# A change to a kernel

A Trainium2 kernel in raw Bass. Each change is traced through the code before it is run; then its result is given, and at the end why.

## The inputs

From the reference program:

~~~python
kernel_name = 'mk_flamingo_gated_d1_seqx_r4_3d1105'
~~~

The reference program's inputs, by name, type and shape:

~~~text
x: float32 [2, 512, 1024]
ctx_4096: float32 [2, 1024, 1024]
g_xattn: float32 [1]
g_ffn: float32 [1]
L0_xattn_x1_scale: float32 [1]
L0_xattn_x1_zp: float32 [1]
L0_xattn_x2_scale: float32 [1]
L0_xattn_x2_zp: float32 [1]
L0_ffn_W_gate: float32 [1024, 8]
L0_ffn_b_gate: float32 [8]
L0_ffn_W_e: float32 [8, 1024, 1024]
L0_ffn_b_e: float32 [8, 1024]
~~~

## The kernel

This version passes the check below. Parts that the changes do not touch are left out, as marked.

~~~python
import concourse.bass as bass
from concourse import mybir
from contextlib import ExitStack
def flamingo_gated_moe(nc, x, ctx_kv, small, W_gate, W_e, b_e, out):
    f32, f32r, bf16, f16 = mybir.dt.float32, mybir.dt.float32r, mybir.dt.bfloat16, mybir.dt.float16
    i32, u32, u8 = mybir.dt.int32, mybir.dt.uint32, mybir.dt.uint8
    ALU, ACT = mybir.AluOpType, mybir.ActivationFunctionType
    AX = mybir.AxisListType
    P = 128
    B, S, D = x.shape
    E = W_e.shape[0]
    KT = D // P
    NT = B * S // P
# ... lines 14 to 20 stand in the diff
    EPS = 1e-5
    WSZ = KT * D
    NCH = 4
    CK = KT // NCH
    CW = WSZ // NCH
    x_t = x.rearrange("b (n p) d -> (b n) p d", p=P)
    out_rows = out.rearrange("b s d -> (b s) d")
    out_t = out.rearrange("b (n p) d -> (b n) p d", p=P)
    ctx_t = ctx_kv.rearrange("b (k p) d -> (b k) p d", p=P)
    w_t = W_e.rearrange("e p k h -> p e k h")
    y_dram = nc.dram_tensor("y_scratch", (NT * P, D), f32, kind="Internal").ap()
    y_t = y_dram.rearrange("(n p) d -> n p d", p=P)
    NQ = 4
    QD = D // NQ
    QP = P // NQ
    y_quarters = y_dram.rearrange("t (q d) -> (t q) d", q=NQ)
    ctx = ExitStack()
    with ctx:
        def sb(name, shape, dt):
            return ctx.enter_context(nc.sbuf_tensor(name, shape, dt))
        def sem(name):
            return ctx.enter_context(nc.semaphore(name))
        KB = 1024
        arena = sb("arena", [P, 200 * KB], u8)
        base = nc.sbuf_base - 200 * KB
        def at(name, shape, dt, off):
            return nc.alloc_sbuf_tensor_at(name, shape, dt, offset=base + off)
        WHI, WLO, STG, YT, GB, RES, BIA = 0, 64 * KB, 128 * KB, 160 * KB, 176 * KB, 184 * KB, 192 * KB
        w_hi = at("w_hi", [P, 2 * WSZ], f32r, WHI)
        w_lo = at("w_lo", [P, 2 * WSZ], f32r, WLO)
        stage = at("stage", [P, KT, D], f32, STG)
        yT_hi = [at(f"yT_hi{q}", [P, KT, P], f32r, YT + 4 * KB * q) for q in range(2)]
        yT_lo = [at(f"yT_lo{q}", [P, KT, P], f32r, YT + 8 * KB + 4 * KB * q) for q in range(2)]
        y_rows = [at(f"y_rows{q}", [P, D], f32, GB + 4 * KB * q) for q in range(2)]
        res = [at(f"res{q}", [P, D], f32, RES + 4 * KB * q) for q in range(2)]
        bias = at("bias", [P, 2 * D], f32, BIA)
        xt = at("xt", [P, NT, D], f32, WHI + 32 * KB)
        q1T = at("q1T", [P, NT, KT, P], bf16, WLO + 16 * KB)
# ... lines 59 to 65 stand in the diff
        u8c = at("u8c", [P, 4, D], u8, RES)
        ident_b = sb("ident_b", [P, P], bf16)
        ident_f = sb("ident_f", [P, P], f32)
        ones_b = at("ones_b", [P, P], bf16, YT + 8 * KB)
        before = at("before", [P, P], bf16, YT + 8 * KB + 256)
        iota_f = at("iota_f", [P, 32], f32, YT + 8 * KB + 512)
        wg = at("wg", [P, KT, E], f32, YT + 10 * KB)
        tri = at("tri", [P, E + 1, E], f32, YT + 10 * KB + 256)
        iota_pe = at("iota_pe", [P, P, E], bf16, WLO + 32 * KB)
# ... lines 75 to 80 stand in the diff
        par = sb("par", [P, 6 + E], f32)
        bg = par[:, 6:6 + E]
        drv = sb("drv", [P, 16], f32)
        INV1, INV2, D1, D2, C1, C1D1, C1D2, C1KDD, C2, TX, TF, R1, R2, V1, V2, V3 = range(16)
# ... lines 85 to 87 left out
        def dv(c):
            return drv[:, c:c + 1]
# ... lines 90 to 93 left out
        lnv = sb("lnv", [P, 2, 6, NT], f32)
        STD, RST, T1, T2, AA, BB = range(6)
        rsum = sb("rsum", [P, NT], f32)
        lg = sb("lg", [P, TPB, E], f32)
        rank = sb("rank", [P, TPB, E], f32)
        sel = sb("sel", [P, NT + 1, E], bf16)
# ... lines 100 to 104 left out
        pL = sb("pL", [P, NT, E], bf16)
# ... lines 106 to 109 left out
        sv = at("sv", [P, 6, NS], f32, RES + 5 * KB)
        tokens = sb("tokens", [P, E * SPE], f32)
        tok_abs = sb("tok_abs", [P, E * SPE], f16)
# ... lines 113 to 122 stand in the diff
        ps = [ctx.enter_context(nc.psum_tensor(f"ps{i}", [P, HB * 512], f32)) for i in range(2)]
        ps_q = ctx.enter_context(nc.psum_tensor("ps_q", [P, KT, P], bf16))
        ps_y = ctx.enter_context(nc.psum_tensor("ps_y", [P, KT, P], f32))
        ps_s = ctx.enter_context(nc.psum_tensor("ps_s", [P, 512], f32))
        ps_c = ps_s[:, NT + NT * E:]
        ps_g = ps_q[:, :, :].rearrange("p k c -> p (k c)").bitcast(f32)
        ps_o = ps_s[:, :].bitcast(bf16).rearrange("p (k c) -> p k c", c=P)
# ... lines 130 to 138 stand in the diff
        s_ctx = [sem(f"ctx_landed{i}") for i in range(CB)]
        s_w = [sem(f"w_landed{c}") for c in range(NCH)]
        s_bias = [sem(f"bias_landed{q}") for q in range(2)]
# ... lines 142 to 164 left out
        s_att = sem("attn_in_psum")
        s_xn = sem("x_new_ready")
        s_rp = sem("rowsums_in_psum")
# ... lines 168 to 175 stand in the diff
        s_lg = sem("logits_read")
        s_sel = sem("selection_ready")
        s_cnt = sem("counts_in_psum")
        s_pos = sem("positions_read")
# ... lines 180 to 185 stand in the diff
        s_idx = sem("indices_ready")
        s_qidx = sem("quarter_indices_ready")
        s_col = sem("columns_ready")
        s_tab = sem("schedule_ready")
        s_hi = sem("w_hi_done")
        s_lo = sem("w_lo_done")
        s_gi = sem("slot_indices_ready")
        s_pp = sem("params_step")
        s_perm = sem("first_rows_in_order")
        s_g = [sem(f"gathered{q}") for q in range(2)]
        s_tp = sem("slot_yT_in_psum")
        s_eh = sem("slot_yT_hi_ready")
        s_el = sem("slot_yT_lo_ready")
        s_mm = sem("slot_matmuls_done")
        s_free = sem("slot_psum_free")
        s_post = sem("slot_result_ready")
        s_sc = sem("slot_scattered")
# ... lines 203 to 228 left out
        def wait_q1(eng, i):
            if i in POOL_Q1:
                eng.wait_ge(s_q1p, POOL_Q1.index(i) + 1)
            else:
                eng.wait_ge(s_q1, DVE_Q1.index(i) + 1)
        def wait_y(eng, i):
            eng.wait_ge(s_y, i + 1)
# ... lines 236 to 243 stand in the diff
            return n_used
        def entry(eng, field, slot, hi, lo=0):
            return eng.value_load(tab[0:1, bass.ds(slot + field, 1)], min_val=lo, max_val=hi)
        def settle(eng):
            eng.sem_inc(s_settled, 1)
        @block.sync
        def _(sp):
# ... lines 251 to 256 left out
            def load_w0(c):
                wait_quantised_ctx(sp, KT + 2 * c + 1)
                sp.dma_start(stage[:, CK * c:CK * (c + 1), :], w_t[:, 0, CK * c:CK * (c + 1), :]).then_inc(s_w[c], 16)
            def load_w1(c):
                sp.wait_ge(s_lo, c + 1)
                sp.dma_start(stage[:, CK * c:CK * (c + 1), :], w_t[:, 1, CK * c:CK * (c + 1), :]).then_inc(s_w[c], 16)
            def load_bias(e):
# ... lines 264 to 272 stand in the diff
            for k in (0, 1):
                load_ctx(k)
# ... lines 275 to 287 left out
            for i in range(2):
                store_y(i)
                load_w1(i)
            for i in range(2, TPB):
# ... lines 292 to 306 stand in the diff
                    settle(sp)
                    sp.wait_ge(s_lo, n * NCH - NCH + c + 1)
                    sp.dma_start(stage[:, CK * c:CK * (c + 1), :],
                                 w_t[:, bass.ds(n, 1), CK * c:CK * (c + 1), :].rearrange("p e k h -> p (e k) h")
                                 ).then_inc(s_w[c], 16)
                sp.wait_ge(s_post, entry(sp, BAS - 1, n, MAX_SLOTS, lo=1))
                settle(sp)
                for q in range(2):
                    with sp.If((n & 1) == q):
                        sp.dma_start(bias[:, q * D:(q + 1) * D],
# ... lines 317 to 322 stand in the diff
            pool.memset(ident_f[:, :], 0.0)
            pool.memset(ones_b[:, :], 1.0)
# ... lines 325 to 355 left out
            def link(ins):
                n_steps[0] += 1
                ins.then_inc(s_pp, 1)
                pool.wait_ge(s_pp, n_steps[0])
# ... lines 360 to 398 left out
            pool.wait_ge(s_att, TPB)
            pool.iota(iota_pe[:, :, :], [[1, P], [0, E]], base=0, channel_multiplier=0,
# ... lines 401 to 448 stand in the diff
            def quantise_ctx(k):
                act.wait_ge(s_ctx[k % CB], 16 * (k // CB + 1))
                if k >= 4:
                    wait_centred_ctx(act, k - 4)
                act.activation(u8c[:, k % 4, :], stage[:, k % CB, :], ACT.Identity, scale=dv(INV2),
                               bias=par[:, 3:4]).then_inc(s_uc, 1)
            def std(which, i, n, count):
                act.wait_ge(s_var[which], count)
                act.activation(lnv[:, which, STD, i:i + n], mv[:, which, i:i + n, 1], ACT.Sqrt,
                               bias=eps[:, :]).then_inc(s_std[which], 1)
            def keep_q1T(i):
                act.wait_ge(s_qt, i + 1)
                act.activation(q1T[:, i, :, :], (ps_o if i in (1, 3, 5) else ps_q)[:, :, :], ACT.Copy).then_inc(s_qe, 1)
            def keep_colsum_hi(b):
                act.wait_ge(s_cp, b + 1)
# ... lines 464 to 473 stand in the diff
                if i in YT_AFTER_GATE:
                    act.wait_ge(s_gate, YT_AFTER_GATE[i] + 1)
                act.activation(yT[YT_HOME[i]][:, :, :], ps_y[:, :, :], ACT.Copy).then_inc(s_ye, 1)
            def split_hi0(c):
# ... lines 478 to 483 stand in the diff
                    wait_q1(act, i - 2)
                act.activation(u8x[:, i % 2, :], xt[:, i, :], ACT.Identity, scale=lnv[:, 0, AA, i:i + 1],
                               bias=lnv[:, 0, BB, i:i + 1]).then_inc(s_xq, 1)
# ... lines 487 to 547 left out
            keep_yT(5)
            std(1, 7, 1, 6)
# ... lines 550 to 593 stand in the diff
        def _(dve):
            n_steps = [0]
            def link(ins):
                n_steps[0] += 1
                ins.then_inc(s_v, 1)
                dve.wait_ge(s_v, n_steps[0])
# ... lines 600 to 660 left out
            def read_rowsums(b):
                dve.wait_ge(s_rp, b + 1)
                dve.tensor_scalar(rsum[:, b * TPB:(b + 1) * TPB], rows_in[b],
                                  dv(C1D2), dv(C1KDD), ALU.mult, ALU.add).then_inc(s_rs, 1)
# ... lines 665 to 683 left out
            def sign(g):
                a, e = GROUPS[g]
                n = e - a
                r = slice(a, e)
                u = lambda t: t[:, 0:n, :]
                link(dve.tensor_scalar(u(flip), sel[:, r, :], -2.0, 1.0, ALU.mult, ALU.add))
                dve.tensor_tensor(sgn[:, r, :], u(flip), tok1[:, r].unsqueeze(2).to_broadcast([P, n, E]), ALU.mult)
                link(dve.scalar_tensor_tensor(u(nback), u(rank), float(TOPK),
                                              back[:, r].unsqueeze(2).to_broadcast([P, n, E]), ALU.is_ge, ALU.mult))
            def positions(g):
                a, e = GROUPS[g]
                r = slice(a, e)
                u = lambda t: t[:, 0:e - a, :]
                dve.wait_ge(s_cnt, g + 1)
                dve.tensor_tensor(u(pos), u(nback), ps_c[:, a * E:e * E].rearrange("p (i e) -> p i e", e=E),
                                  ALU.add).then_inc(s_pos, 1)
                dve.wait_ge(s_pos, g + 1)
                link(dve.tensor_scalar(pH[:, r, :], u(pos), 1.0 / P, -0.498, ALU.mult, ALU.add))
                link(dve.scalar_tensor_tensor(pL[:, r, :], pH[:, r, :], -float(P), u(pos), ALU.mult, ALU.add))
            def slot_matrix(g):
                a, e = GROUPS[g]
                r = slice(a * E, e * E)
                per_slot = lambda t: t[:, a:e, :].rearrange("p i e -> p (i e)").unsqueeze(2).to_broadcast([P, (e - a) * E, SPE])
                link(dve.tensor_tensor(cmp[:, r, :], per_slot(pH),
                                       iota_f[:, 0:SPE].unsqueeze(1).to_broadcast([P, (e - a) * E, SPE]), ALU.is_equal))
                dve.tensor_tensor(R[:, r, :], cmp[:, r, :], per_slot(sgn), ALU.mult).then_inc(s_R, 1)
            def make_onehot(i):
                dve.tensor_tensor(onehot[i][:, :, :], pL[:, i, :].unsqueeze(1).to_broadcast([P, P, E]),
                                  iota_pe[:, :, :], ALU.is_equal).then_inc(s_oh, 1)
# ... lines 713 to 720 stand in the diff
                dve.tensor_tensor(w_lo[:, dst], stage[:, CK * c:CK * (c + 1), :].rearrange("p k h -> p (k h)"),
                                  w_hi[:, dst].bitcast(f32), ALU.subtract).then_inc(s_lo, 1)
# ... lines 723 to 768 left out
            select(0)
            scales(1, 6, 1, 5)
# ... lines 771 to 809 stand in the diff
            ends = base_[:, 1:E].unsqueeze(1).to_broadcast([P, NS, E - 1])
            starts = base_[:, 0:E - 1].unsqueeze(1).to_broadcast([P, NS, E - 1])
            per_expert = lambda a: a.unsqueeze(1).to_broadcast([P, NS, E - 1])
            link(dve.tensor_tensor(sc[:, 0], slot_no, ends, ALU.is_ge))
# ... lines 814 to 868 stand in the diff
            pe.wait_ge(s_const, 1)
            def keep_clock(n, into):
                for _ in range(n):
                    pe.matmul(into, ident_b[:, :], fill[:, :], start=True, stop=True)
# ... lines 873 to 906 left out
            def transpose_y(i):
                wait_y(pe, i)
                if i == 0:
                    pe.wait_ge(s_rs, 1)
# ... lines 911 to 917 stand in the diff
                    pe.wait_ge(s_qe, i + 1)
                    for k in range(KT):
                        last = pe.matmul(rows_in[b][:, i % TPB:i % TPB + 1], q1T[:, i, k, :], ones_b[:, 0:1],
                                         start=(k == 0), stop=(k == KT - 1))
                last.then_inc(s_rp, 1)
            def gate(i):
                if i == 0:
                    pe.wait_ge(s_wg, 16)
# ... lines 926 to 935 stand in the diff
                                     start=(k == 0), stop=(k == KT - 1))
                last.then_inc(s_gate, 1)
            def counts(g):
                first, end = GROUPS[g]
                if end == NT:
                    end = NT + 1
                pe.wait_ge(s_sel, g + 1)
                if g:
                    pe.wait_ge(s_pos, g)
                cols = lambda a: ps_c[:, a * E:end * E].rearrange("p (i e) -> p i e", e=E)
                pe.matmul(cols(first), before[:, :], sel[:, first:end, :], start=True, stop=False)
                for j in range(min(end - 1, NT)):
                    a = max(first, j + 1)
# ... lines 949 to 954 stand in the diff
                    pe.wait_ge(s_oh, i + 1)
                    for e in range(E):
                        last = pe.matmul(ps_i[:, e * SPE:(e + 1) * SPE], onehot[i][:, :, e], R[:, i * E + e, :],
                                         start=False, stop=(i == NT - 1 and e == E - 1))
                if end == NT:
                    last.then_inc(s_idx_ps, 1)
# ... lines 961 to 1028 left out
            attend_after(7)
            attend_quarters(7, 0, 2)
            transpose_y(4)
# ... lines 1032 to 1072 stand in the diff
                    if k % CK == 0:
                        pe.wait_ge(s_lo, expert * NCH + (k // CK + 1))
# ... lines 1075 to 1109 left out
~~~

## The check

Each version is built for the chip and then run in the instruction-level simulator with its race detector on. The run must end, and the outputs must be finite and agree with the reference within bounds. A version can fail by a data race, a semaphore race, a deadlock, NaN or inf, wrong values, a read of memory that it has not written, or a refusal by the build. The simulator fills memory that was never written with NaN and refuses most reads of bytes that still belong to an earlier tile.

## Change 1, to the kernel above

~~~diff
--- before.py
+++ after.py
@@ -14,7 +14,7 @@
     TPB = S // P
     HB = D // 512
     TOPK = 2
-    MAX_SLOTS = (TOPK * NT * P - E) // P + E
+    MAX_SLOTS = (TOPK * NT * P - E) // P + E + 1
     SPE = B * S // P
     NS = MAX_SLOTS + 4
     QMID = 128.0
@@ -59,7 +59,11 @@
         q2 = at("q2", [P, B * KT, D], bf16, WLO + 32 * KB)
         q1 = at("q1", [P, 4, D], bf16, BIA)
         yT = [at(f"yT{q}", [P, KT, P], f32, (YT, YT + 4 * KB, WLO + 40 * KB, WLO + 44 * KB)[q]) for q in range(4)]
-        y = [at(f"y{q}", [P, D], f32, GB + 4 * KB * q) for q in range(2)]
+        NY = 3
+        y = [at(f"y{q}", [P, D], f32, (GB, GB + 4 * KB, RES + 4 * KB)[q]) for q in range(NY)]
+        yE_hi = at("yE_hi", [P, KT, P], f32r, WLO + 56 * KB)
+        yE_lo = at("yE_lo", [P, KT, P], f32r, WLO + 60 * KB)
+        in_order = [at("in_order0", [P, D], f32, WLO + 60 * KB), res[0]]
         CB = KT
         cs = at("cs", [P, B, D], bf16, YT + 12 * KB)
         u8x = at("u8x", [P, 2, D], u8, WLO + 14 * KB)
@@ -75,6 +79,7 @@
         pw = at("pw", [P, 4, TPB, E, E], bf16, WLO + 34 * KB)
         cmp = at("cmp", [P, NT * E, SPE], f16, WLO + 36 * KB)
         R = at("R", [P, NT * E, SPE], f16, WLO + 37 * KB)
+        oh_first = [at(f"oh_first{b}", [P, TPB, P], bf16, WLO + 38 * KB + KB * b) for b in range(B)]
         onehot = [at(f"onehot{i}", [P, P, E], bf16, WLO + 40 * KB + 2 * KB * i) for i in range(NT)]
         tok1 = sb("tok1", [P, NT], f32)
         back = sb("back", [P, NT], f32)
@@ -113,10 +118,13 @@
         spread = at("spread", [P, NQ, P], f16, YT + 8 * KB + 768)
         quarter = sb("quarter", [P, 1], f32)
         svi = sb("svi", [P, NS], u8)
-        tab = sb("tab", [P, 4 * NS + E + 1], i32)
-        EXPERT, WOFF, NXT, COL, BAS = 0, NS, 2 * NS, 3 * NS, 4 * NS
-        idx = sb("idx", [P, E * SPE], u32)
-        weight = sb("weight", [P, E * SPE], f32)
+        tab = sb("tab", [P, 2 * NS + E + 1], i32)
+        PACK, COL, BAS = 0, NS, 2 * NS
+        PACK_MAX = E * SPE * E * E - 1
+        idx = sb("idx", [P, (E + 1) * SPE], u32)
+        weight = sb("weight", [P, (E + 1) * SPE], f32)
+        early = sb("early", [P, 12], f32)
+        FULL, NFULL, THR, A0, W0, A1, V1F, W1, N1 = range(9)
         qidx = sb("qidx", [P, (E + 1) * SPE, NQ], u32)
         gidx = sb("gidx", [P, 2, NQ], u32)
         sidx = sb("sidx", [P, 2], u32)
@@ -130,9 +138,12 @@
         ps_k = ps_y[:, :, :].rearrange("p k c -> p (k c)")
         ps_i = ps[1][:, 0:E * SPE]
         ps_r = ps[1][:, 512:512 + NQ * E * SPE]
+        first_in = ps_s[:, 48:49]
+        full_in = ps_s[:, 49:50]
+        second_in = ps_s[:, 50:52]
         rows_in = (ps_k[:, 0:TPB], ps_s[:, 0:TPB])
-        gates_in = (ps_s[:, NT:NT + TPB * E], ps_g[:, 0:TPB * E], ps[0][:, 0:E])
-        GROUPS = ((0, TPB), (TPB, NT - 1), (NT - 1, NT))
+        gates_in = (ps_s[:, NT:NT + TPB * E], ps_g[:, 0:TPB * E])
+        GROUPS = ((0, TPB), (TPB, NT))
         s_par = sem("small_inputs_landed")
         s_wg = sem("gate_landed")
         s_x = [sem(f"x_landed{i}") for i in range(NT)]
@@ -168,8 +179,9 @@
         s_rs = sem("rowsums_ready")
         s_y = sem("y_ready")
         s_oa = sem("x_new_with_rowsum")
+        s_oap = sem("x_new_with_rowsum_by_pool")
         s_oi = sem("x_new_stored")
-        s_ys = [sem(f"y_stored{q}") for q in range(2)]
+        s_ys = [sem(f"y_stored{q}") for q in range(NY)]
         s_yt = sem("yT_in_psum")
         s_ye = sem("yT_ready")
         s_gate = sem("gating_in_psum")
@@ -180,6 +192,10 @@
         s_iota = sem("positions_pattern_ready")
         s_oh = sem("onehots_ready")
         s_R = sem("slot_matrix_ready")
+        s_ohf = sem("first_onehots_ready")
+        s_fp = sem("first_rows_placed")
+        s_fx = sem("first_row_numbers_ready")
+        s_first = sem("first_rows_gathered")
         s_idx_ps = sem("indices_in_psum")
         s_abs = sem("token_numbers_ready")
         s_spread = sem("token_numbers_spread")
@@ -236,8 +252,8 @@
         def slab(i):
             return i % 2 if i < TPB else (i + 1) % 2
         def slots(eng, body):
-            n_used = eng.value_load(tab[0:1, BAS + E:BAS + E + 1], min_val=E, max_val=MAX_SLOTS)
-            with eng.Fori(0, (MAX_SLOTS + 1) // 2) as turn:
+            n_used = eng.value_load(tab[0:1, BAS + E:BAS + E + 1], min_val=E + 1, max_val=MAX_SLOTS)
+            with eng.Fori(1, (MAX_SLOTS + 1) // 2) as turn:
                 for q in range(2):
                     with eng.If(turn * 2 + q < n_used):
                         body(turn * 2 + q, q, turn)
@@ -264,9 +280,12 @@
                 sp.dma_start(bias[:, e * D:(e + 1) * D], b_e[e].partition_broadcast(P)).then_inc(s_bias[e], 16)
             def store_y(i):
                 wait_y(sp, i)
-                sp.dma_start(y_t[i], y[i % 2][:, :]).then_inc(s_ys[i % 2], 16)
+                sp.dma_start(y_t[i], y[i % NY][:, :]).then_inc(s_ys[i % NY], 16)
             def store_x_new(i):
-                sp.wait_ge(s_oa, i + 1)
+                if i < TPB:
+                    sp.wait_ge(s_oap, i + 1)
+                else:
+                    sp.wait_ge(s_oa, i - TPB + 1)
                 sp.dma_start(out_t[i], xt[:, i, :]).then_inc(s_oi, 16)
             for i in (0, 1):
                 load_x(i)
@@ -292,15 +311,18 @@
                 store_y(i)
             for i in range(TPB):
                 store_x_new(i)
+            store_y(4)
             sp.wait_ge(s_qt, NT)
             for e in range(2):
                 load_bias(e)
+            store_y(5)
+            load_w1(2)
+            store_y(6)
+            store_y(7)
+            load_w1(3)
             for i in range(TPB, NT):
-                store_y(i)
-            for i in range(TPB, NT - 2):
                 store_x_new(i)
-            load_w1(2)
-            load_w1(3)
+            sp.wait_ge(s_tab, 1)
             with sp.Fori(2, E) as n:
                 for c in range(NCH):
                     sp.wait_ge(s_hi, n * NCH - NCH + c + 1)
@@ -317,6 +339,12 @@
                                      b_e[bass.ds(n, 1), :].rearrange("a d -> (a d)").partition_broadcast(P)
                                      ).then_inc(s_bias[q], 16)
                 sp.nop()
+            n_used = sp.value_load(tab[0:1, BAS + E:BAS + E + 1], min_val=E + 1, max_val=MAX_SLOTS)
+            sp.wait_ge(s_sc, n_used * 16)
+            settle(sp)
+            sp.wait_ge(s_g[0], ((n_used + 2) >> 1) * (16 * NQ))
+            sp.wait_ge(s_g[1], ((n_used + 1) >> 1) * (16 * NQ) + 16)
+            settle(sp)
         @block.gpsimd
         def _(pool):
             pool.memset(ident_b[:, :], 0.0)
@@ -401,48 +429,63 @@
                       allow_small_or_imprecise_dtypes=True).then_inc(s_iota, 1)
             centre_q1(6)
             def add_rowsum(i):
-                pool.wait_ge(s_rs, i // TPB + 1)
+                pool.wait_ge(s_rs, 1)
                 wait_y(pool, i)
-                pool.tensor_scalar(xt[:, i, :], xt[:, i, :], rsum[:, i:i + 1], 1.0, ALU.add, ALU.mult).then_inc(s_oa, 1)
-            for i in range(NT):
-                add_rowsum(i)
-            for i in (NT - 2, NT - 1):
-                pool.wait_ge(s_oa, i + 1)
-                pool.dma_start(out_t[i], xt[:, i, :]).then_inc(s_sc, 16)
+                pool.tensor_scalar(xt[:, i, :], xt[:, i, :], rsum[:, i:i + 1], 1.0, ALU.add, ALU.mult).then_inc(s_oap, 1)
+            def split_lo0(c):
+                pool.wait_ge(s_hi, c + 1)
+                pool.wait_ge(s_rs, c - 1)
+                pool.wait_ge(s_att, TPB * (c - 1))
+                pool.wait_ge(s_lo, c)
+                dst = slice(c * CW, (c + 1) * CW)
+                pool.tensor_tensor(w_lo[:, dst], stage[:, CK * c:CK * (c + 1), :].rearrange("p k h -> p (k h)"),
+                                   w_hi[:, dst].bitcast(f32), ALU.subtract).then_inc(s_lo, 1)
             def gather(q):
                 for b in range(NQ):
                     pool.indirect_dma_start(out=y_rows[q][:, b * QD:(b + 1) * QD], out_offset=None, in_=y_quarters[:, :],
                                             in_offset=bass.IndirectOffsetOnAxis(ap=gidx[:, q, b:b + 1], axis=0)
                                             ).then_inc(s_g[q], 16)
-            for q in range(2):
-                pool.wait_ge(s_ys[q], 16 * NT // 2)
-            pool.wait_ge(s_idx, 1)
-            pool.indirect_dma_start(out=y_rows[0][:, :], out_offset=None, in_=y_dram[:, :],
-                                    in_offset=bass.IndirectOffsetOnAxis(ap=idx[:, 0:1], axis=0)).then_inc(s_g[0], 16)
+            for i in range(TPB):
+                add_rowsum(i)
+            split_lo0(2)
+            for i in range(TPB - 1, TPB - 1 - NY, -1):
+                pool.wait_ge(s_ys[i % NY], 16 * (i // NY + 1))
+            pool.wait_ge(s_fx, 1)
+            pool.indirect_dma_start(out=res[0][:, :], out_offset=None, in_=y_dram[:, :],
+                                    in_offset=bass.IndirectOffsetOnAxis(ap=sidx[:, 0:1], axis=0)).then_inc(s_first, 16)
+            split_lo0(3)
+            for i in range(NT - 1, NT - 1 - NY, -1):
+                pool.wait_ge(s_ys[i % NY], 16 * (i // NY + 1))
+            pool.wait_ge(s_fx, 2)
+            pool.indirect_dma_start(out=y_rows[1][:, :], out_offset=None, in_=y_dram[:, :],
+                                    in_offset=bass.IndirectOffsetOnAxis(ap=sidx[:, 1:2], axis=0)).then_inc(s_g[1], 16)
             pool.wait_ge(s_gi, 1)
+            gather(0)
+            pool.wait_ge(s_oi, 16 * NT)
+            def scatter(q):
+                pool.indirect_dma_start(out=out_rows[:, :],
+                                        out_offset=bass.IndirectOffsetOnAxis(ap=sidx[:, q:q + 1], axis=0),
+                                        in_=res[q][:, :], in_offset=None, compute_op=ALU.add).then_inc(s_sc, 16)
+            pool.wait_ge(s_gi, 2)
             gather(1)
-            pool.wait_ge(s_gi, 2)
-            pool.wait_ge(s_perm, 2)
+            pool.wait_ge(s_post, 1)
+            scatter(0)
+            pool.wait_ge(s_gi, 3)
             gather(0)
-            pool.wait_ge(s_oi, 16 * (NT - 2))
-            pool.wait_ge(s_sc, 32)
+            pool.wait_ge(s_sc, 16)
+            pool.wait_ge(s_post, 2)
+            scatter(1)
             def step(slot, q, turn):
-                pool.wait_ge(s_gi, slot * 2 + 3)
+                pool.wait_ge(s_gi, slot + 2)
                 settle(pool)
                 gather(1 - q)
-                pool.wait_ge(s_gi, slot * 2 + 4)
-                pool.wait_ge(s_sc, slot * 16 + 32)
+                pool.wait_ge(s_sc, slot * 16)
                 settle(pool)
                 pool.wait_ge(s_post, slot + 1)
                 settle(pool)
-                pool.indirect_dma_start(out=out_rows[:, :],
-                                        out_offset=bass.IndirectOffsetOnAxis(ap=sidx[:, q:q + 1], axis=0),
-                                        in_=res[q][:, :], in_offset=None, compute_op=ALU.add).then_inc(s_sc, 16)
+                scatter(q)
             pool.wait_ge(s_tab, 1)
-            n = slots(pool, step)
-            pool.wait_ge(s_sc, n * 16 + 32)
-            pool.wait_ge(s_g[0], ((n + 2) >> 1) * (16 * NQ) + 16)
-            pool.wait_ge(s_g[1], ((n + 3) >> 1) * (16 * NQ))
+            slots(pool, step)
         @block.scalar
         def _(act):
             act.dma_start(par[:, :], small.partition_broadcast(P)).then_inc(s_par, 16)
@@ -464,10 +507,10 @@
                 act.activation(cs[:, b, :], (ps_k if b == 0 else ps[0])[:, :], ACT.Copy).then_inc(s_csh, 1)
             def normalise(i):
                 act.wait_ge(s_ab[1], SCALE2[i])
-                if i >= 2:
-                    act.wait_ge(s_ys[i % 2], 16 * (i // 2))
-                    act.wait_ge(s_yt, i - 1)
-                act.activation(y[i % 2][:, :], xt[:, i, :], ACT.Identity, scale=lnv[:, 1, AA, i:i + 1],
+                if i >= NY:
+                    act.wait_ge(s_ys[i % NY], 16 * (i // NY))
+                    act.wait_ge(s_yt, i - NY + 1)
+                act.activation(y[i % NY][:, :], xt[:, i, :], ACT.Identity, scale=lnv[:, 1, AA, i:i + 1],
                                bias=lnv[:, 1, BB, i:i + 1]).then_inc(s_y, 1)
             def keep_yT(i):
                 act.wait_ge(s_yt, i + 1)
@@ -478,6 +521,9 @@
                 act.wait_ge(s_w[c], 16)
                 act.activation(w_hi[:, c * CW:(c + 1) * CW], stage[:, CK * c:CK * (c + 1), :].rearrange("p k h -> p (k h)"),
                                ACT.Copy).then_inc(s_hi, 1)
+            def add_rowsum(i):
+                act.wait_ge(s_rs, 2)
+                act.activation(xt[:, i, :], xt[:, i, :], ACT.Identity, bias=rsum[:, i:i + 1]).then_inc(s_oa, 1)
             def quantise_x(i):
                 act.wait_ge(s_ab[0], i // 2 + 1)
                 if i >= 2:
@@ -550,44 +596,51 @@
             keep_yT(6)
             normalise(7)
             keep_yT(7)
-            def evacuate_hi(slot, q):
-                act.activation(yT_hi[q][:, :, :], ps_y[:, :, :], ACT.Copy).then_inc(s_eh, 1)
-            def pick_rows(slot, q):
-                col = entry(act, COL, slot, (E + 1) * SPE - 1)
+            def evacuate_hi(slot, into):
+                act.wait_ge(s_tp, slot + 1)
+                act.activation(into[:, :, :], ps_y[:, :, :], ACT.Copy).then_inc(s_eh, 1)
+            def pick_rows(q, col):
                 act.activation(gidx[:, q, :], qidx[:, bass.ds(col, 1), :].rearrange("p c b -> p (c b)"),
                                ACT.Copy).then_inc(s_gi, 1)
+            def split_hi(c, half, chunk):
+                act.wait_ge(s_w[c], chunk)
+                act.activation(w_hi[:, bass.ds(half * WSZ + c * CW, CW)],
+                               stage[:, CK * c:CK * (c + 1), :].rearrange("p k h -> p (k h)"),
+                               ACT.Copy).then_inc(s_hi, 1)
+            def put_in_order(slot, rows):
+                for h in range(HB):
+                    act.activation(in_order[slot][:, h * 512:(h + 1) * 512].rearrange("p (k q c) -> p k q c", q=NQ, c=QP),
+                                   rows[:, :].rearrange("p (q k c) -> p k q c", q=NQ, c=QP)[:, h * KT // 2:(h + 1) * KT // 2],
+                                   ACT.Copy).then_inc(s_perm, 1)
+            for i in range(TPB, NT - 1):
+                add_rowsum(i)
+            act.wait_ge(s_first, 16)
+            put_in_order(0, res[0])
+            add_rowsum(NT - 1)
+            evacuate_hi(0, yE_hi)
+            act.wait_ge(s_g[1], 16)
+            put_in_order(1, y_rows[1])
+            evacuate_hi(1, yT_hi[1])
+            act.wait_ge(s_col, 1)
+            cols = [act.value_load(tab[0:1, COL + i:COL + i + 1], min_val=0, max_val=(E + 1) * SPE - 1) for i in (2, 3)]
             act.wait_ge(s_qidx, 1)
-            act.wait_ge(s_col, 1)
-            pick_rows(1, 1)
-            pick_rows(2, 0)
-            act.wait_ge(s_g[0], 16)
-            for h in range(HB):
-                act.activation(res[0][:, h * 512:(h + 1) * 512].rearrange("p (k q c) -> p k q c", q=NQ, c=QP),
-                               y_rows[0][:, :].rearrange("p (q k c) -> p k q c", q=NQ, c=QP)[:, h * KT // 2:(h + 1) * KT // 2],
-                               ACT.Copy).then_inc(s_perm, 1)
-            act.wait_ge(s_tp, 1)
-            evacuate_hi(0, 0)
+            pick_rows(0, cols[0])
+            pick_rows(1, cols[1])
+            act.wait_ge(s_oi, 16 * NT)
+            for c in range(NCH):
+                split_hi(c, 1, 32)
+            evacuate_hi(2, yT_hi[0])
             act.wait_ge(s_tab, 1)
-            act.wait_ge(s_oi, 16 * (NT - 2))
-            act.wait_ge(s_sc, 32)
+            pick_rows(0, act.value_load(tab[0:1, COL + 4:COL + 5], min_val=0, max_val=(E + 1) * SPE - 1))
             def step(slot, q, turn):
-                act.wait_ge(s_mm, slot + 1)
-                nxt = entry(act, NXT, slot, E - 1)
-                def split_hi(c):
-                    act.wait_ge(s_w[c], nxt * 16 + 16)
-                    act.activation(w_hi[:, bass.ds((nxt & 1) * WSZ + c * CW, CW)],
-                                   stage[:, CK * c:CK * (c + 1), :].rearrange("p k h -> p (k h)"),
-                                   ACT.Copy).then_inc(s_hi, 1)
-                act.wait_ge(s_tp, slot + 2)
-                evacuate_hi(slot + 1, 1 - q)
-                pick_rows(slot + 3, 1 - q)
-                act.wait_ge(s_sc, slot * 16 + 16)
+                act.wait_ge(s_mm, slot)
                 settle(act)
-                col = entry(act, COL, slot, E * SPE - 1)
-                act.activation(sidx[:, q:q + 1], idx[:, bass.ds(col, 1)], ACT.Copy).then_inc(s_gi, 1)
+                nxt = (entry(act, PACK, slot, PACK_MAX) >> 3) & (E - 1)
+                evacuate_hi(slot + 1, yT_hi[1 - q])
+                pick_rows(1 - q, entry(act, COL, slot + 3, (E + 1) * SPE - 1))
                 with act.If(nxt > 0):
                     for c in range(NCH):
-                        split_hi(c)
+                        split_hi(c, nxt & 1, nxt * 16 + 16)
                 act.nop()
             slots(act, step)
         @block.vector
@@ -713,8 +766,33 @@
             def x_stats(i):
                 dve.wait_ge(s_x[i], 16)
                 stats(0, i, i // 2 + 1 if i % 2 else 0)
-            def evacuate_lo(q):
-                dve.tensor_tensor(yT_lo[q][:, :, :], ps_y[:, :, :], yT_hi[q][:, :, :].bitcast(f32),
+            def first_onehot(b):
+                r = slice(b * TPB, (b + 1) * TPB)
+                dve.tensor_tensor(oh_first[b][:, :, :], pL[:, r, 0:1].to_broadcast([P, TPB, P]),
+                                  iota_pe[:, :, 0].unsqueeze(1).to_broadcast([P, TPB, P]), ALU.is_equal).then_inc(s_ohf, 1)
+            def fl(c):
+                return early[:, c:c + 1]
+            def rows_of(q, tokens_in, magnitude):
+                link(dve.scalar_tensor_tensor(fl(magnitude), tokens_in, -1.0, tokens_in, ALU.mult, ALU.max))
+                dve.tensor_scalar(sidx[:, q:q + 1], fl(magnitude), 1.0, -1.0, ALU.max, ALU.add).then_inc(s_fx, 1)
+            def first_rows():
+                dve.wait_ge(s_fp, 1)
+                link(dve.tensor_copy(fl(V1F), first_in))
+                rows_of(0, fl(V1F), A0)
+                link(dve.tensor_scalar(fl(FULL), full_in, float(P), None, ALU.is_ge))
+                dve.tensor_scalar(fl(W0), fl(V1F), 0.0, dv(C2), ALU.is_lt, ALU.mult)
+                dve.tensor_scalar(fl(NFULL), fl(FULL), -1.0, 1.0, ALU.mult, ALU.add)
+                link(dve.tensor_scalar(fl(THR), fl(FULL), float(S), -float(S), ALU.mult, ALU.add))
+            def second_rows():
+                dve.wait_ge(s_fp, 2)
+                link(dve.tensor_scalar(fl(N1), second_in[:, 1:2], fl(FULL), None, ALU.mult))
+                link(dve.scalar_tensor_tensor(fl(V1F), second_in[:, 0:1], fl(NFULL), fl(N1), ALU.mult, ALU.add))
+                rows_of(1, fl(V1F), A1)
+                dve.tensor_scalar(fl(W1), fl(V1F), fl(THR), dv(C2), ALU.is_lt, ALU.mult)
+            def evacuate_lo(slot, into):
+                dve.wait_ge(s_eh, slot + 1)
+                hi = yE_hi if into is yE_lo else yT_hi[yT_lo.index(into)]
+                dve.tensor_tensor(into[:, :, :], ps_y[:, :, :], hi[:, :, :].bitcast(f32),
                                   ALU.subtract).then_inc(s_el, 1)
             def split_lo(c, chunk_no, dst):
                 dve.wait_ge(s_hi, chunk_no)
@@ -771,39 +849,32 @@
             sign(0)
             positions(0)
             dve.wait_ge(s_iota, 1)
-            make_onehot(0)
             x_new(7)
             stats(1, 7, 6)
-            make_onehot(1)
+            first_onehot(0)
             slot_matrix(0)
             scales(1, 7, 1, 6)
-            make_onehot(2)
-            make_onehot(3)
+            first_rows()
+            for i in range(TPB):
+                make_onehot(i)
+            read_rowsums(1)
             select(1)
             sign(1)
             positions(1)
+            first_onehot(1)
+            slot_matrix(1)
             make_onehot(4)
-            read_rowsums(1)
+            second_rows()
             make_onehot(5)
-            slot_matrix(1)
-            select(2)
             make_onehot(6)
-            sign(2)
-            positions(2)
-            slot_matrix(2)
             make_onehot(7)
-            dve.wait_ge(s_idx_ps, 1)
-            link(dve.tensor_copy(tokens[:, :], ps_i))
-            dve.scalar_tensor_tensor(tok_abs[:, :], tokens[:, :], -1.0, tokens[:, :], ALU.mult, ALU.max).then_inc(s_abs, 1)
+            evacuate_lo(0, yE_lo)
             count, base_, rest = cnt[:, 0, :], cnt[:, 1, :], cnt[:, 2, :]
-            dve.wait_ge(s_abs, 1)
-            dve.tensor_scalar(idx[:, :], tok_abs[:, :], 1.0, -1.0, ALU.max, ALU.add).then_inc(s_idx, 1)
             link(dve.tensor_scalar(cnt8[:, :], ps_c[:, NT * E:(NT + 1) * E], 1.0 / P, 0.494, ALU.mult, ALU.add))
             link(dve.tensor_scalar(count[:, 0:E], cnt8[:, :], 1.0, None, ALU.max))
-            dve.wait_ge(s_spread, 1)
-            dve.tensor_scalar(qidx[:, 0:E * SPE, :].rearrange("p c b -> p b c"), ps_r.rearrange("p (b c) -> p b c", b=NQ),
-                              float(NQ), quarter[:, :], ALU.mult, ALU.add).then_inc(s_qidx, 1)
-            dve.tensor_scalar(rest[:, 0:E], count[:, 0:E], -1.0, float(SPE), ALU.mult, ALU.add)
+            link(dve.tensor_scalar(count[:, 0:1], count[:, 0:1], fl(NFULL), 2.0, ALU.add, ALU.max))
+            link(dve.tensor_scalar(rest[:, 0:E], count[:, 0:E], -1.0, float(SPE), ALU.mult, ALU.add))
+            dve.tensor_tensor(rest[:, 0:1], rest[:, 0:1], fl(NFULL), ALU.add)
             link(dve.tensor_tensor(tri9[:, :, :], tri[:, :, :], count[:, 0:E].unsqueeze(1).to_broadcast([P, E + 1, E]), ALU.mult))
             link(dve.tensor_reduce(base_[:, 0:E + 1], tri9[:, :, :], axis=AX.X, op=ALU.add))
             slot_no = iota_f[:, 0:NS].unsqueeze(2).to_broadcast([P, NS, E - 1])
@@ -814,55 +885,74 @@
             dve.tensor_reduce(sv[:, 0, :], sc[:, 0], axis=AX.X, op=ALU.add)
             link(dve.tensor_tensor(sc[:, 1], sc[:, 0], per_expert(rest[:, 0:E - 1]), ALU.mult))
             link(dve.tensor_reduce(sv[:, 1, :], sc[:, 1], axis=AX.X, op=ALU.add))
-            dve.tensor_tensor(tab[:, COL:COL + NS], sv[:, 1, :], iota_f[:, 0:NS], ALU.add).then_inc(s_col, 1)
+            link(dve.scalar_tensor_tensor(sv[:, 2, :], sv[:, 1, :], fl(NFULL), iota_f[:, 0:NS], ALU.subtract, ALU.add))
+            dve.tensor_copy(tab[:, COL:COL + NS], sv[:, 2, :]).then_inc(s_col, 1)
+            dve.wait_ge(s_idx_ps, 1)
+            link(dve.tensor_copy(tokens[:, :], ps_i))
+            dve.scalar_tensor_tensor(tok_abs[:, :], tokens[:, :], -1.0, tokens[:, :], ALU.mult, ALU.max).then_inc(s_abs, 1)
             link(dve.tensor_tensor(sc[:, 0], slot_no, starts, ALU.is_equal))
             link(dve.tensor_tensor(sc[:, 1], sc[:, 0], per_expert(iota_f[:, 1:E]), ALU.mult))
             link(dve.tensor_reduce(sv[:, 4, :], sc[:, 1], axis=AX.X, op=ALU.add))
-            dve.tensor_copy(tab[:, NXT:NXT + NS], sv[:, 4, :])
-            dve.tensor_scalar(weight[:, :], tokens[:, :], 0.0, dv(C2), ALU.is_lt, ALU.mult)
-            link(dve.tensor_scalar(svi[:, :], sv[:, 0, :], 0.5, -0.25, ALU.mult, ALU.add))
-            link(dve.tensor_copy(sv[:, 2, :], svi[:, :]))
-            link(dve.scalar_tensor_tensor(sv[:, 3, :], sv[:, 2, :], -2.0, sv[:, 0, :], ALU.mult, ALU.add))
-            dve.tensor_copy(tab[:, EXPERT:EXPERT + NS], sv[:, 0, :])
-            dve.tensor_scalar(tab[:, WOFF:WOFF + NS], sv[:, 3, :], float(WSZ), None, ALU.mult)
+            dve.wait_ge(s_spread, 1)
+            dve.tensor_scalar(qidx[:, 0:E * SPE, :].rearrange("p c b -> p b c"), ps_r.rearrange("p (b c) -> p b c", b=NQ),
+                              float(NQ), quarter[:, :], ALU.mult, ALU.add).then_inc(s_qidx, 1)
+            link(dve.scalar_tensor_tensor(sv[:, 3, :], sv[:, 4, :], float(E), sv[:, 0, :], ALU.mult, ALU.add))
+            dve.scalar_tensor_tensor(tab[:, PACK:PACK + NS], sv[:, 2, :], float(E * E), sv[:, 3, :], ALU.mult, ALU.add)
             dve.tensor_copy(tab[:, BAS:BAS + E + 1], base_[:, 0:E + 1]).then_inc(s_tab, 1)
+            dve.wait_ge(s_abs, 1)
+            dve.tensor_scalar(idx[:, 0:E * SPE], tok_abs[:, :], 1.0, -1.0, ALU.max, ALU.add).then_inc(s_idx, 1)
+            dve.tensor_scalar(weight[:, 0:E * SPE], tokens[:, :], 0.0, dv(C2), ALU.is_lt, ALU.mult)
             dve.wait_ge(s_idx, 1)
             dve.wait_ge(s_tab, 1)
             def turn_rows(q, quartered):
-                dve.wait_ge(s_g[q], quartered * (16 * NQ) + (16 if q == 0 else 0))
+                dve.wait_ge(s_g[q], quartered * (16 * NQ) + 16 * q)
                 settle(dve)
                 dve.transpose(ps_y[:, :, :].rearrange("p k (b r) -> p k b r", b=NQ),
                               y_rows[q][:, :].rearrange("p (b k r) -> p k b r", b=NQ, k=KT)).then_inc(s_tp, 1)
-            dve.wait_ge(s_eh, 1)
-            evacuate_lo(0)
-            for c in range(NCH // 2, NCH):
-                split_lo(c, c + 1, slice(c * CW, (c + 1) * CW))
-            dve.wait_ge(s_el, 1)
+            def add_bias(q, half):
+                dve.tensor_tensor(res[q][:, :], ps[q][:, :], bias[:, bass.ds(half * D, D)], ALU.add).then_inc(s_free, 1)
+            def weigh(q, by):
+                dve.tensor_scalar(res[q][:, :], res[q][:, :], 0.0, by, ALU.max, ALU.mult).then_inc(s_post, 1)
+            def split_lo1(c):
+                split_lo(c, NCH + c + 1, slice(WSZ + c * CW, WSZ + (c + 1) * CW))
+            evacuate_lo(1, yT_lo[1])
+            split_lo1(0)
+            dve.wait_ge(s_bias[0], 16)
+            dve.wait_ge(s_mm, 1)
+            add_bias(0, 0)
+            dve.wait_ge(s_free, 3)
+            weigh(0, fl(W0))
+            split_lo1(1)
+            turn_rows(0, 1)
+            evacuate_lo(2, yT_lo[0])
+            split_lo1(2)
+            dve.wait_ge(s_el, 3)
             turn_rows(1, 1)
-            dve.wait_ge(s_oi, 16 * (NT - 2))
-            dve.wait_ge(s_sc, 32)
+            split_lo1(3)
+            dve.wait_ge(s_mm, 2)
+            add_bias(1, 0)
+            dve.wait_ge(s_free, 4)
+            weigh(1, fl(W1))
             def step(slot, q, turn):
-                nxt = entry(dve, NXT, slot, E - 1)
-                dve.wait_ge(s_eh, slot + 2)
-                evacuate_lo(1 - q)
+                pack = entry(dve, PACK, slot, PACK_MAX)
+                expert, nxt, col = pack & (E - 1), (pack >> 3) & (E - 1), pack >> 6
+                evacuate_lo(slot + 1, yT_lo[1 - q])
                 dve.wait_ge(s_el, slot + 2)
-                turn_rows(q, turn + 1 + q)
+                turn_rows(q, turn + 1)
                 with dve.If(nxt > 0):
                     for c in range(NCH):
                         split_lo(c, nxt * NCH + c + 1, bass.ds((nxt & 1) * WSZ + c * CW, CW))
-                woff = entry(dve, WOFF, slot, WSZ)
-                expert = entry(dve, EXPERT, slot, E - 1)
                 for b in range(2):
-                    with dve.If(woff == b * WSZ):
+                    with dve.If((expert & 1) == b):
                         dve.wait_ge(s_bias[b], ((expert + 2) >> 1) * 16)
                         settle(dve)
-                col = entry(dve, COL, slot, E * SPE - 1)
-                dve.wait_ge(s_mm, slot + 2)
-                dve.wait_ge(s_sc, slot * 16 + 16)
-                dve.tensor_tensor(res[q][:, :], ps[q][:, :], bias[:, bass.ds(woff >> 3, D)], ALU.add).then_inc(s_free, 1)
+                dve.wait_ge(s_sc, slot * 16 - 16)
+                settle(dve)
+                dve.tensor_copy(sidx[:, q:q + 1], idx[:, bass.ds(col, 1)])
+                dve.wait_ge(s_mm, slot + 1)
+                add_bias(q, expert & 1)
                 dve.wait_ge(s_free, slot + 3)
-                dve.tensor_scalar(res[q][:, :], res[q][:, :], 0.0, weight[:, bass.ds(col, 1)],
-                                  ALU.max, ALU.mult).then_inc(s_post, 1)
+                weigh(q, weight[:, bass.ds(col, 1)])
             slots(dve, step)
         @block.tensor
         def _(pe):
@@ -911,7 +1001,7 @@
                 if i >= 1:
                     pe.wait_ge(s_ye, i)
                 for k in range(KT):
-                    last = pe.transpose(ps_y[:, k, :], y[i % 2][:, k * P:(k + 1) * P], ident_f[:, :])
+                    last = pe.transpose(ps_y[:, k, :], y[i % NY][:, k * P:(k + 1) * P], ident_f[:, :])
                 last.then_inc(s_yt, 1)
             def rowsums(b):
                 for i in range(b * TPB, (b + 1) * TPB):
@@ -926,10 +1016,8 @@
                     pe.wait_ge(s_qe, 6)
                 if i == TPB:
                     pe.wait_ge(s_qe, NT)
-                if i == NT - 1:
-                    pe.wait_ge(s_xn, NT)
                 pe.wait_ge(s_ye, i + 1)
-                g = i // TPB + i // (NT - 1)
+                g = i // TPB
                 into = gates_in[g][:, (i - GROUPS[g][0]) * E:(i - GROUPS[g][0] + 1) * E]
                 for k in range(KT):
                     last = pe.matmul(into, yT[YT_HOME[i]][:, k, :], wg[:, k, :],
@@ -949,6 +1037,38 @@
                     last = pe.matmul(cols(a), ones_b[:, :], sel[:, j:j + 1, :].to_broadcast([P, end - a, E]),
                                      start=False, stop=(j == min(end - 1, NT) - 1))
                 last.then_inc(s_cnt, 1)
+            def full_count():
+                for j in range(TPB):
+                    pe.matmul(full_in, ones_b[:, :], sel[:, j, 0:1], start=(j == 0), stop=(j == TPB - 1))
+            def place_first():
+                pe.wait_ge(s_ohf, 1)
+                pe.wait_ge(s_R, 1)
+                for i in range(TPB):
+                    for c in (0, TPB):
+                        last = pe.matmul(first_in, oh_first[0][:, i, :], R[:, i * E, c:c + 1],
+                                         start=(i == 0 and c == 0), stop=(i == TPB - 1 and c == TPB))
+                last.then_inc(s_fp, 1)
+            def place_second():
+                pe.wait_ge(s_ohf, 2)
+                pe.wait_ge(s_R, 2)
+                for i in range(NT):
+                    last = pe.matmul(second_in, oh_first[i // TPB][:, i % TPB, :], R[:, i * E, 0:2],
+                                     start=(i == 0), stop=(i == NT - 1))
+                last.then_inc(s_fp, 1)
+            def turn_first(slot):
+                for k in range(KT):
+                    if k % (KT // HB) == 0:
+                        pe.wait_ge(s_perm, slot * HB + 1 + k // (KT // HB))
+                    last = pe.transpose(ps_y[:, k, :], in_order[slot][:, k * P:(k + 1) * P], ident_f[:, :])
+                last.then_inc(s_tp, 1)
+            def products(q, lhs, w, first, end):
+                for k in range(first, end):
+                    for h in range(HB):
+                        last = pe.matmul(ps[q][:, h * 512:(h + 1) * 512], lhs[:, k, :],
+                                         w[:, k * D + h * 512:k * D + (h + 1) * 512],
+                                         start=(k == 0 and w is w_hi and lhs in (yE_hi, yT_hi[1])),
+                                         stop=(k == KT - 1 and lhs in (yE_lo, yT_lo[1])))
+                return last
             def place_rows(g, first, end):
                 pe.wait_ge(s_R, g + 1)
                 for i in range(first, end):
@@ -1032,41 +1152,61 @@
             attend_quarters(7, 2, 4)
             counts(0)
             fold(7)
+            full_count()
             transpose_y(5)
             gate(4)
             transpose_y(6)
             gate(5)
+            place_first()
             gate(6)
             pe.wait_ge(s_xn, NT - 1)
             pe.matmul(ps_i.rearrange("p (a b) -> p a b", b=E), ones_b[:, :],
                       sel[:, NT:NT + 1, :].to_broadcast([P, SPE, E]), start=True, stop=False)
-            place_rows(0, 0, 2)
             transpose_y(7)
             rowsums(1)
+            place_rows(0, 0, 1)
+            gate(7)
+            place_rows(0, 1, 3)
+            pe.wait_ge(s_ye, NT)
             counts(1)
-            gate(7)
-            place_rows(0, 2, TPB)
-            counts(2)
-            place_rows(1, TPB, NT - 1)
-            place_rows(2, NT - 1, NT)
-            keep_clock(2, ps[0][:, 512:1024])
+            turn_first(0)
+            place_rows(0, 3, TPB)
+            pe.wait_ge(s_xn, NT)
+            pe.wait_ge(s_hi, NCH)
+            pe.wait_ge(s_eh, 1)
+            products(0, yE_hi, w_hi, 0, 3)
+            place_second()
+            products(0, yE_hi, w_hi, 3, KT)
+            pe.wait_ge(s_lo, 2)
+            products(0, yE_hi, w_lo, 0, 2)
+            place_rows(1, 4, 5)
+            products(0, yE_hi, w_lo, 2, 4)
+            place_rows(1, 5, 6)
+            pe.wait_ge(s_lo, 3)
+            products(0, yE_hi, w_lo, 4, 6)
+            place_rows(1, 6, 7)
+            pe.wait_ge(s_lo, 4)
+            products(0, yE_hi, w_lo, 6, KT)
+            place_rows(1, 7, NT)
+            pe.wait_ge(s_el, 1)
+            products(0, yE_lo, w_hi, 0, 3)
             pe.wait_ge(s_abs, 1)
             for b in range(NQ):
                 last = pe.matmul(ps_r[:, b * E * SPE:(b + 1) * E * SPE], spread[:, b, :], tok_abs[:, :], start=True, stop=True)
             last.then_inc(s_spread, 1)
-            keep_clock(14, ps[0][:, 512:1024])
-            for k in range(KT):
-                if k % (KT // 2) == 0:
-                    pe.wait_ge(s_perm, 1 + k // (KT // 2))
-                last = pe.transpose(ps_y[:, k, :], res[0][:, k * P:(k + 1) * P], ident_f[:, :])
-            last.then_inc(s_tp, 1)
-            keep_clock(6, ps[0][:, 512:1024])
+            products(0, yE_lo, w_hi, 3, 5)
+            turn_first(1)
+            products(0, yE_lo, w_hi, 5, KT).then_inc(s_mm, 1)
+            pe.wait_ge(s_qidx, 1)
+            pe.wait_ge(s_eh, 2)
+            products(1, yT_hi[1], w_hi, 0, KT)
+            products(1, yT_hi[1], w_lo, 0, KT)
+            pe.wait_ge(s_el, 2)
+            products(1, yT_lo[1], w_hi, 0, KT).then_inc(s_mm, 1)
             pe.wait_ge(s_tab, 1)
-            pe.wait_ge(s_idx_ps, 1)
-            pe.sem_inc(s_mm, 1)
             def step(slot, q, turn):
-                expert = entry(pe, EXPERT, slot, E - 1)
-                woff = entry(pe, WOFF, slot, WSZ)
+                expert = entry(pe, PACK, slot, PACK_MAX) & (E - 1)
+                woff = (expert & 1) * WSZ
                 pe.wait_ge(s_free, slot + 1)
                 pe.wait_ge(s_el, slot + 1)
                 for k in range(KT):
~~~

### Trace

1. The diff, hunk by hunk.
- `MAX_SLOTS` grows by one.
- `y` gets three buffers, the third at `RES + 4 * KB`. `yE_hi`, `yE_lo` and `in_order` are added in WLO+56..64 KB.
- `oh_first` is added at WLO+38..40 KB.
- `tab` is packed, `idx` and `weight` grow, and `early` is added.
- `first_in`, `full_in` and `second_in` are columns 48..51 of `ps_s`. The third gate group goes.
- New semaphores: `s_oap`, a third `s_ys`, `s_ohf`, `s_fp`, `s_fx`, `s_first`.
- `slots` starts at turn 1.
- SP: stores are reordered and final waits added.
- Pool: `split_lo0`, early gathers, `scatter`.
- ACT: `add_rowsum`, `put_in_order`, `split_hi`.
- DVE: `first_rows`, `second_rows`, a new table, slots 0 and 1 by hand.
- PE: `full_count`, `place_first`, `place_second`, `turn_first`, `products`.

2. Sizes. With B=2, S=512, D=1024 and E=8: NT=8, TPB=4, SPE=8, and MAX_SLOTS = 2040//128+8+1 = 24, so NS=28. The loop covers turns 1..11, slots 2..23. `COL` at slot+3 reaches 26, below 28. PACK: 63*64+7*8+7 = 4095 = `PACK_MAX`. The fields decode by `& 7`, `>> 3 & 7` and `>> 6`. This closes.

3. Schedule arithmetic. Let expert 0 own K tokens of batch 0. If K<128, NFULL=1: slot 0 takes batch 0, and slot 1 takes column 0 with threshold -512, so only batch 1 tokens keep a weight. If K>=128, THR=0 and slot 1 uses column 1. Expert 1 begins at slot count0 with column count0 + (8-count0+NFULL) - NFULL = 8 = SPE. The values hold together.

4. Gather counts. Slots 2, 3 and 4 are gathered ahead, then slot+3 each step, up to n+2. For n=9, even slots 2..10 give 5 gathers and (11>>1)=5; odd slots 3..11 give 5 and (10>>1)=5, plus the early 16. `turn_rows(1, 1)` waits for 64+16. These agree.

5. Could SP and Pool deadlock? `load_w1(2)` needs `s_lo` 3, from `split_lo0(2)`, which needs `s_hi` 3, `s_rs` 1, `s_att` 4 and `s_lo` 2, none from y6. `load_w1(3)` needs `s_lo` 4; before it Pool waits for the stores of tiles 1, 2 and 3 and for `s_fx` 1, which rests on `place_first` and `first_rows`. No cycle appears in the printed lines.

6. Does `w_lo` overwrite live data? `split_lo0(2)` covers q1T tiles 0..3 and waits for `s_rs` 1 and `s_att` 4; `split_lo0(3)` waits for 2 and 8. `split_lo1(0)` covers `R` and `oh_first`, but follows `s_eh` 2, hence `turn_first(1)`, which PE issues after all row placing. `split_lo1(3)` covers `yE_*` and follows `wait_ge(s_mm, 1)`. Ordered. `w_hi` half 1 lies on `xt`; `s_oi` 16*NT guards it.

7. `products` accumulation. Slot 0 starts at k=0 with `yE_hi` and `w_hi`, and stops at k=7 with `yE_lo`. Nothing else opens a group in `ps[0]` meanwhile. `products(1, ...)` reuses `ps[1]` after `wait_ge(s_qidx, 1)`, which follows the DVE reads of `ps_i` and `ps_r`. This closes.

8. Is the third `y` buffer free when reused? It spans RES+4..8 KB. The unchanged `sv = at("sv", [P, 6, NS], f32, RES + 5 * KB)` lies inside it. `store_y(5)` reads y[2] and signals `s_ys[2]` to 32. DVE writes `sv[:, 0, :]` after waiting for `s_fp` 2 and `s_eh` 1. Who waits for `s_ys[2] >= 32`? Only Pool, before its second gather; that reaches DVE through `s_g[1]`, ACT and `s_eh` 2. `evacuate_lo(1, yT_lo[1])` stands after the `sv` writes. `s_eh` 1 depends on `s_first`, whose Pool waits cover stores 1..3. `normalise(6)` and `normalise(7)` wait for stores 3 and 4. The old lines cannot name `s_ys[2]`, which did not exist. So the DMA read of y[2] for tile 5 and the DVE write of `sv` have no ordering path: a write-after-read race.

9. `ps_s` bank. `first_rows` reads `first_in` and `full_in` after `s_fp` 1. PE continues after `place_first`: `gate(6)`, the `ps_i` seed, `transpose_y(7)`, `rowsums(1)`. `rowsums(1)` writes `ps_s[:, 0:TPB]`, the same 2 KiB bank and the same quadrants. Does anything hold it? `transpose_y(7)` needs `s_y` 8, hence `scales(1, 7, 1, 6)`, which DVE issues before `first_rows`. `rowsums` otherwise waits for `s_qe`. So PE may write the bank while DVE reads it. The Trainium skill's PSUM page says such accesses by two engines must be ordered by bank and quadrant, even at disjoint columns.

10. The same question for `full_count`. It writes `full_in` after `counts(0)` and `fold(7)`, without a wait of its own, while `positions(0)` reads `ps_c` in the same bank after `s_cnt` 1. The old `counts` waits for `s_pos` before a second group, but `full_count` has no such wait. The body of `fold` is left out, so only step 9 is firm for this bank.

11. The remaining reuse of `ps_y`: `turn_first(0)` follows `wait_ge(s_ye, NT)`, and `turn_first(1)` follows `s_el` 1. `y_rows[1]` is filled after `s_fx` 2, behind all y transposes and the last three stores. `res[0]` is rewritten by DVE only after `s_mm` 1, later than `turn_first(1)`. These close.

12. Weighing: the arithmetic, counts and waits for progress hold, so wrong values or a hang look unlikely. Two unordered pairs remain on the printed lines: PE `rowsums(1)` against the DVE read of `first_in` in one bank, met first, and the tile 5 store against `sv`. A race detector that judges by ordering should report one of them. The remaining doubt is whether it counts pairs that are far apart in time or only share a bank.

Verdict before the run: it fails with a data race (chance of passing: 27 in 100).

### Result

The version failed with a data race.

~~~text
PsumBankConflict: PSUM bank conflict (core 0): DVE READ(ps_s) and the earlier PE WRITE(ps_s) both use PSUM bank 7, partitions 0-31, and nothing orders them: the earlier instruction is PE instruction #375 and engine DVE is only synchronized with PE instructions through #369.
Prior Instruction I-2231 :  PE Matmult out=[dt.float32@ps_s_set+49:[[512, 128], [1, 1]]] in=[dt.bfloat16@sel_set+24:[[72, 128], [1, 1]], dt.bfloat16@ones_b_78_set:[[128, 128], [1, 128]]] start_tensor_calc=False stop_tensor_calc=True tile_size=(128, 128) tile_position=(0, 0) 
Current Instruction I-1300 : DVE TensorTensor wait:S[counts_in_psum]>=1 out=[dt.float32@pos_set:[[32, 128], [1, 32]]] in=[dt.float32@nback_set:[[32, 128], [1, 32]], dt.float32@ps_s_set+72:[[512, 128], [1, 32]]] op=AluOpType.add  update:S[positions_read]++1
~~~

## Trying a fix

Step 10 found it. PE #375 writes `ps_s+49`, `full_in`, at `sel_set+24` (j=3 of `full_count`); `positions(0)` reads `ps_s+72`, ordered only through #369. `full_count` needs `s_pos` 1. The patch also closes the `rowsums(1)` and `sv` pairs of steps 9 and 8.

~~~diff
--- before.py
+++ after.py
@@ -779,6 +779,6 @@
                 dve.wait_ge(s_fp, 1)
                 link(dve.tensor_copy(fl(V1F), first_in))
+                link(dve.tensor_scalar(fl(FULL), full_in, float(P), None, ALU.is_ge))
                 rows_of(0, fl(V1F), A0)
-                link(dve.tensor_scalar(fl(FULL), full_in, float(P), None, ALU.is_ge))
                 dve.tensor_scalar(fl(W0), fl(V1F), 0.0, dv(C2), ALU.is_lt, ALU.mult)
                 dve.tensor_scalar(fl(NFULL), fl(FULL), -1.0, 1.0, ALU.mult, ALU.add)
@@ -870,4 +870,5 @@
             make_onehot(7)
             evacuate_lo(0, yE_lo)
+            dve.wait_ge(s_ys[2], 32)
             count, base_, rest = cnt[:, 0, :], cnt[:, 1, :], cnt[:, 2, :]
             link(dve.tensor_scalar(cnt8[:, :], ps_c[:, NT * E:(NT + 1) * E], 1.0 / P, 0.494, ALU.mult, ALU.add))
@@ -1039,4 +1040,5 @@
                 last.then_inc(s_cnt, 1)
             def full_count():
+                pe.wait_ge(s_pos, 1)
                 for j in range(TPB):
                     pe.matmul(full_in, ones_b[:, :], sel[:, j, 0:1], start=(j == 0), stop=(j == TPB - 1))
@@ -1164,4 +1166,5 @@
                       sel[:, NT:NT + 1, :].to_broadcast([P, SPE, E]), start=True, stop=False)
             transpose_y(7)
+            pe.wait_ge(s_fx, 1)
             rowsums(1)
             place_rows(0, 0, 1)
~~~

`s_pos` 1 follows the DVE read. With `full_in` read before `rows_of`, `s_fx` 1 covers both reads ahead of `rowsums(1)`, and `s_ys[2]` 32 covers the tile 5 store ahead of `sv`. The producers of these counts do not depend on the waiting instructions, so no deadlock is expected. Left-out buffers that may share the third `y` buffer, and the early gather beside later stores to `y_dram`, are the main remaining risks. Chance of passing: 66 in 100.

The patched version passed the check.

The run confirms that the three orders together let the check pass; the patched version was not run on a chip. The patch cures the reported race. No run tested the `s_fx` or `s_ys[2]` hunks alone. PE now waits for `positions(0)` and again for `rows_of`, and DVE waits for the tile 5 store before the `cnt8` line, earlier than `sv` needs. The `full_in` matmuls could instead stand before the `s_cnt` increment.

## Why change 1 failed

The rule that decides the case, in the message and on the Trainium skill's PSUM page: two engines that share a bank and a quadrant must be ordered, whatever the columns. Before the change, the printed lines had no PE write to `ps_s` between `counts(0)` and the DVE read that its increment releases.

A chip would be harmed if the two accesses overlap: the PSUM page reports collision errors and wrong reads even at disjoint columns.

The trace in hindsight. Right outcome, but the reported cause was ranked out. Step 10 named the exact pair, then left it open on the unprinted body of `fold`: "only step 9 is firm for this bank" is false, since the message shows `full_count` unordered with `positions(0)`. Step 12's "met first" for `rowsums(1)` is false: the checker stopped at `positions(0)`, which DVE issues before `first_rows`. Its count, "Two unordered pairs remain on the printed lines", leaves out the reported pair, so its forecast that the detector "should report one of them" is false too. Step 1 places all of `in_order` in WLO+56..64 KB, which is false: its second entry is `res[0]`. The verdict does not turn on this.

The patched version also orders the pairs of steps 9 and 8, but no run reported either or tested its hunk alone. The runs settle only step 10.

To carry over. When a matmul group is added into a PSUM bank that another engine already reads after a semaphore, and the two share a quadrant, check that the new writes come before that semaphore's increment or are ordered after the read, directly or through other waits, even when the columns differ.
